# A change to a kernel

A Trainium2 kernel in Tile. Each change is traced through the code before it is run; then its result is given, and at the end why.

## The inputs

From the reference program:

~~~python
kernel_name = 'mk_conv_seq_d2_conv_nhwc64_633ae2'
~~~

The reference program's inputs, by name, type and shape:

~~~text
x: float32 [8, 128, 128, 64]
L0_conv_w_q: float32 [64, 8]
L0_conv_b_q: float32 [8]
L0_conv_w_k: float32 [64, 8]
L0_conv_b_k: float32 [8]
L0_conv_w_v: float32 [64, 64]
L0_conv_b_v: float32 [64]
L0_conv_gamma: float32 [1]
L1_conv_g1: float32 [64]
L1_conv_b1: float32 [64]
L1_conv_g2: float32 [64]
L1_conv_b2: float32 [64]
L1_conv_w_te: float32 [64, 128]
L1_conv_b_te: float32 [128]
L1_conv_w_fc: float32 [256, 256]
L1_conv_b_fc: float32 [256]
L1_conv_w_tp: float32 [128, 64]
L1_conv_b_tp: float32 [64]
L1_conv_w_fe: float32 [64, 128]
L1_conv_b_fe: float32 [128]
L1_conv_w_dw: float32 [3, 3, 1, 128]
L1_conv_b_dw: float32 [128]
L1_conv_w_fp: float32 [128, 64]
L1_conv_b_fp: float32 [64]
~~~

## The kernel

This version passes the check below.

~~~python
from contextlib import ExitStack
import numpy as np
import concourse.bass as bass
import concourse.tile as tile
from concourse import mybir
from concourse._compat import with_exitstack
from concourse.masks import make_identity
F32 = mybir.dt.float32
BF16 = mybir.dt.bfloat16
I32 = mybir.dt.int32
AF = mybir.ActivationFunctionType
ALU = mybir.AluOpType
AX = mybir.AxisListType
PSUM = bass.MemoryType.PSUM
DRAM = bass.MemoryType.DRAM
P = 128
C = 64
D8 = 8
HID = 128
R = 32
NBLK = P // R
NEG = -1.0e30
EPS = 1e-3
GROUPS = [[0, 64]] + [list(range(k, min(k + 4, 64))) for k in range(1, 64, 4)]
CH = 8
LN = 16
def dft_tables():
    n = np.arange(P)
    kw = np.arange(64)
    ang = 2.0 * np.pi * (np.outer(n, kw) % P) / P
    rw = np.stack([np.cos(ang), -np.sin(ang)], axis=2)
    rw[:, 0, 1] = np.where(n % 2 == 0, 1.0, -1.0)
    rw = rw.reshape(P, P)
    full = 2.0 * np.pi * (np.outer(n, n) % P) / P
    cos, sin = np.cos(full), np.sin(full)
    k = np.arange(64)
    back = 2.0 * np.pi * (np.outer(k, n) % P) / P
    re = 2.0 * np.cos(back) / P
    re[0] = 1.0 / P
    im = -2.0 * np.sin(back) / P
    im[0] = np.where(n % 2 == 0, 1.0, -1.0) / P
    idw = np.concatenate([re, im], axis=0)
    out = np.concatenate([rw, cos, sin, -sin, cos / P, sin / P, -sin / P, idw], axis=1)
    return np.ascontiguousarray(out.astype(np.float32))
TBL_W = 8 * P
def attention(tc, nc, x, w_q, b_q, w_k, b_k, w_v, b_v, gamma, x2):
    NB = x.shape[0]
    with ExitStack() as ctx:
        const = ctx.enter_context(tc.tile_pool(name="a_const", bufs=1))
        xpool = ctx.enter_context(tc.tile_pool(name="a_x", bufs=8))
        p2 = ctx.enter_context(tc.tile_pool(name="a_p2", bufs=2))
        p4 = ctx.enter_context(tc.tile_pool(name="a_p4", bufs=4))
        ps = ctx.enter_context(tc.tile_pool(name="a_ps", bufs=4, space=PSUM))
        ident = const.tile([P, P], F32, tag="ident", name="ident")
        make_identity(nc, ident)
        identb = const.tile([P, P], BF16, tag="identb", name="identb")
        nc.vector.tensor_copy(identb, ident)
        negb = const.tile([P, P], BF16, tag="negb", name="negb")
        nc.vector.tensor_scalar_mul(negb, ident, NEG)
        wq = const.tile([P, 32], F32, tag="wq", name="wq")
        wk = const.tile([P, 32], F32, tag="wk", name="wk")
        bq = const.tile([P, 1], F32, tag="bq", name="bq")
        bk = const.tile([P, 8], F32, tag="bk", name="bk")
        wv = const.tile([P, C], F32, tag="wv", name="wv")
        bv = const.tile([P, C], F32, tag="bv", name="bv")
        gam = const.tile([P, 1], F32, tag="gam", name="gam")
        nc.gpsimd.memset(wq, 0.0)
        nc.gpsimd.memset(wk, 0.0)
        nc.gpsimd.memset(bq, 0.0)
        bk1 = const.tile([P, 1], F32, tag="bk1", name="bk1")
        nc.gpsimd.memset(bk1, 0.0)
        nc.sync.dma_start(out=gam, in_=gamma.unsqueeze(0).to_broadcast([P, 1]))
        for s in range(2):
            nc.sync.dma_start(out=wq[64 * s : 64 * s + 64, 0:D8], in_=w_q)
            nc.sync.dma_start(out=wk[64 * s : 64 * s + 64, 0:D8], in_=w_k)
            nc.sync.dma_start(out=wv[64 * s : 64 * s + 64, :], in_=w_v)
        nc.sync.dma_start(out=bv, in_=b_v.unsqueeze(0).to_broadcast([P, C]))
        for q in range(4):
            nc.sync.dma_start(out=bq[32 * q : 32 * q + D8, :], in_=b_q.unsqueeze(1))
            nc.sync.dma_start(out=bk1[32 * q : 32 * q + D8, :], in_=b_k.unsqueeze(1))
        nc.vector.tensor_copy(bk, bk1.to_broadcast([P, 8]))
        for q in range(4):
            nc.sync.dma_start(out=bk[32 * q + D8 : 32 * q + 2 * D8, :], in_=ident[0:D8, 0:D8])
        nc.vector.tensor_scalar_mul(wv, wv, gam)
        nc.vector.tensor_scalar_mul(bv, bv, gam)
        yh = const.tile([P, P, C + 1], F32, tag="yh", name="yh")
        vbuf = []
        for n in range(3):
            v = const.tile([P, R, C + 1], F32, tag="v%d" % n, name="v")
            nc.gpsimd.memset(v[:, :, C : C + 1], 1.0)
            vbuf.append(v)
        mbuf = []
        for n in range(3):
            m = const.tile([P, 4, 32], F32, tag="m%d" % n, name="m")
            nc.gpsimd.memset(m, 0.0)
            mbuf.append(m)
        class Block:
            def __init__(self, n, xb):
                self.xb = xb
                self.pad = mbuf[n % 3]
                self.mneg = self.pad[:, :, D8 : 2 * D8]
                self.v = vbuf[n % 3]
                self.qt = p2.tile([P, 8, P], F32, tag="qt", name="qt")
                self.kt = p2.tile([P, 8, P], F32, tag="kt", name="kt")
                self.att = {}
            def turn(self):
                self.xts = []
                for t in range(2):
                    tp = ps.tile([P, 8, P], F32, tag="ps", name="tp")
                    for j in range(8):
                        r = 2 * (8 * t + j)
                        nc.tensor.transpose(
                            tp[:, j, :], self.xb[:, r : r + 2, :].rearrange("p s c -> p (s c)"), ident
                        )
                    xt = p4.tile([P, 8, P], F32, tag="xt", name="xt", bufs=3)
                    nc.scalar.copy(xt, tp)
                    self.xts.append(xt)
            def queries(self):
                for w_, t_ in ((wq, self.qt), (wk, self.kt)):
                    pq = ps.tile([P, 2, 4, P], F32, tag="ps", name="pq")
                    for q in range(4):
                        for s in range(2):
                            rows = slice(64 * s, 64 * s + 64)
                            nc.tensor.matmul(
                                pq[32 * q : 32 * q + 32, s, :, :], lhsT=w_[rows, :],
                                rhs=self.xts[q // 2][rows, 4 * (q % 2) : 4 * (q % 2) + 4, :],
                                start=True, stop=True,
                            )
                    dst = t_.rearrange("p (j s) w -> p s j w", s=2)
                    if w_ is wq:
                        nc.scalar.activation(dst, pq, AF.Identity, bias=bq)
                    else:
                        b_ = bk.rearrange("p (j s) -> p s j", s=2).unsqueeze(3).to_broadcast([P, 2, 4, P])
                        nc.vector.tensor_tensor(dst, pq, b_, ALU.add)
            def values(self, t):
                vps = ps.tile([P, 2, 8, C], F32, tag="ps", name="vps")
                for j in range(8):
                    for z in (slice(0, 64), slice(64, 128)):
                        for s in range(2):
                            rows = slice(64 * s, 64 * s + 64)
                            nc.tensor.matmul(
                                vps[z, s, j, :], lhsT=self.xts[t][rows, j, z], rhs=wv[rows, :], start=True, stop=True
                            )
                nc.vector.tensor_tensor(
                    self.v[:, 16 * t : 16 * t + 16, 0:C].rearrange("p (j s) c -> p s j c", s=2), vps,
                    bv.unsqueeze(1).unsqueeze(1).to_broadcast([P, 2, 8, C]), ALU.add,
                )
            def shift(self, mt):
                nc.tensor.transpose(mt, self.pad.rearrange("p q i -> p (q i)"), ident)
                nc.vector.tensor_tensor(self.qt, self.qt, mt.unsqueeze(1).to_broadcast([P, 8, P]), ALU.add)
            def attend(self, a, k, y, extra=None):
                yp = ps.tile([P, 2, 512], F32, tag="ps", name="yp")
                yq = yp[:, :, 0 : 4 * (C + 1)].rearrange("p q (j c) -> p q j c", c=C + 1)
                att = self.att.pop((a, k))
                for q in range(2):
                    for j in range(4):
                        r = 16 * k + 8 * q + 4 * a + j
                        for z in (slice(0, 64), slice(64, 128)):
                            nc.tensor.matmul(
                                yq[z, q, j, :], lhsT=att[:, q, j, z], rhs=self.v[:, r, :], start=True, stop=True
                            )
                if extra is not None:
                    extra(yp)
                dst = y.rearrange("p (k q a j) c -> p k q a j c", k=2, q=2, a=2)[:, k, :, a, :, :]
                nc.scalar.copy(dst, yq)
        def energies(a, k, new, old, masked):
            jobs = []
            if new is not None:
                e1 = ps.tile([P, 2, 4, P], F32, tag="ps", name="e1")
                jobs += [(e1, q, 2 * k + q, new.qt, new.kt, False) for q in range(2)]
            if old is not None:
                e2 = ps.tile([P, 2, 4, P], F32, tag="ps", name="e2")
                jobs += [(e2, q, 2 * (1 - k) + q, old.kt, old.qt, masked) for q in range(2)]
                if masked:
                    for q in range(2):
                        nc.tensor.matmul(
                            e2[:, q, :, :], lhsT=negb, rhs=identb.unsqueeze(1).to_broadcast([P, 4, P]),
                            start=True, stop=False,
                        )
            for j in range(4):
                for e, q, quad, left, right, msk in jobs:
                    rows = slice(32 * quad, 32 * quad + 32)
                    nc.tensor.matmul(
                        e[:, q, j, :], lhsT=left[rows, 4 * a + j, :], rhs=right[rows, 4 * a + j, :],
                        start=not msk, stop=j == 3 or not msk,
                    )
            if new is not None:
                nc.vector.tensor_reduce(
                    new.mneg[:, 2 * k : 2 * k + 2, 4 * a : 4 * a + 4],
                    e1, AX.X, ALU.max, negate=True,
                )
            if old is not None:
                att = p4.tile([P, 2, 4, P], F32, tag="att", name="att", bufs=5)
                nc.scalar.activation(att, e2, AF.Exp)
                old.att[a, 1 - k] = att
        tasks = [(b, way, blk) for b in range(NB) for way in "HW" for blk in range(NBLK)]
        loaded = {}
        state = {}
        img = {}
        later = []
        class Image:
            pass
        def fetch(n):
            if n >= len(tasks):
                return
            b, way, blk = tasks[n]
            xb = loaded[n] = xpool.tile([P, R, C], F32, tag="xb", name="xb")
            lo = blk * R
            if way == "H":
                nc.sync.dma_start(out=xb, in_=x[b, :, lo : lo + R, :])
            else:
                nc.sync.dma_start(out=xb, in_=x[b, lo : lo + R, :, :].rearrange("h w c -> w h c"))
        def begin(n):
            b, way, blk = tasks[n]
            if way == "H":
                if blk == 0:
                    o = img[b] = Image()
                    o.mh = p2.tile([P, P], F32, tag="mh", name="mh")
                    o.mdt = p2.tile([P, 2, P], F32, tag="mdt", name="mdt")
            state[n] = Block(n, loaded.pop(n))
        def target(n):
            b, way, blk = tasks[n]
            o = img[b]
            if way == "H":
                state[n].y = yh[:, blk * R : blk * R + R, :]
            else:
                state[n].y = p2.tile([P, R, C + 1], F32, tag="yw", name="yw", bufs=3)
        def factors(n):
            b, way, blk = tasks[n]
            s, o = state[n], img[b]
            if way == "H":
                nc.vector.tensor_copy(o.mh[:, blk * R : blk * R + R].rearrange("p (q i) -> p q i", q=4), s.mneg)
                return
            mh, mw = o.mdt[:, 0, blk * R : blk * R + R].rearrange("p (q i) -> p q i", q=4), s.mneg
            t = s.t = p2.tile([P, 5, R], F32, tag="tsm", name="tsm")
            nc.gpsimd.tensor_tensor(t[:, 0, :].rearrange("p (q i) -> p q i", q=4), mh, mw, ALU.subtract)
            nc.scalar.activation(t[:, 1, :], t[:, 0, :], AF.Relu)
            nc.scalar.activation(t[:, 2, :], t[:, 0, :], AF.Relu, scale=-1.0)
            nc.scalar.activation(t[:, 1:3, :], t[:, 1:3, :], AF.Exp, scale=-1.0)
        def merge(n):
            b, way, blk = tasks[n]
            s = state.pop(n)
            o = img[b]
            if way == "H":
                if blk == NBLK - 1:
                    tp = ps.tile([P, 2, 512], F32, tag="ps", name="tpm")
                    nc.tensor.transpose(tp[:, 0, 0:P], o.mh, ident)
                    nc.tensor.transpose(tp[:, 1, 0:P], yh[:, :, C], ident)
                    nc.scalar.copy(o.mdt, tp[:, :, 0:P])
                    later.extend((lambda c0=c0: across(o, c0)) for c0 in range(0, C, 8))
                return
            later.append(lambda: divide(s, o, blk))
            later.extend((lambda i=i: combine(s, o, blk, i)) for i in range(0, R, 8))
            later.append(lambda: nc.gpsimd.dma_start(out=x2[b][:, blk * R : blk * R + R, :], in_=s.xb))
        def across(o, c0):
            tp = ps.tile([P, 8, P], F32, tag="ps", name="tpy")
            for c in range(8):
                nc.tensor.transpose(tp[:, c, :], yh[:, :, c0 + c], ident)
            nc.scalar.copy(yh[:, :, c0 : c0 + 8], tp.rearrange("p c h -> p h c"))
        def divide(s, o, blk):
            y, t = s.y, s.t
            dh, dw = o.mdt[:, 1, blk * R : blk * R + R], y[:, :, C]
            nc.gpsimd.tensor_tensor(t[:, 3, :], dh, t[:, 1, :], ALU.mult)
            nc.gpsimd.tensor_tensor(t[:, 4, :], dw, t[:, 2, :], ALU.mult)
            nc.gpsimd.tensor_tensor(t[:, 0, :], t[:, 3, :], t[:, 4, :], ALU.add)
            nc.vector.reciprocal(t[:, 0, :], t[:, 0, :])
            nc.gpsimd.tensor_tensor(
                t[:, 1:3, :], t[:, 1:3, :], t[:, 0, :].unsqueeze(1).to_broadcast([P, 2, R]), ALU.mult
            )
        def combine(s, o, blk, i):
            xv = s.xb[:, i : i + 8, :]
            for k, part in ((1, yh[:, blk * R + i : blk * R + i + 8, 0:C]), (2, s.y[:, i : i + 8, 0:C])):
                nc.gpsimd.tensor_tensor(
                    part, part, s.t[:, k, i : i + 8].unsqueeze(2).to_broadcast([P, 8, C]), ALU.mult
                )
                nc.gpsimd.tensor_tensor(xv, xv, part, ALU.add)
        def flush(n):
            for _ in range(n):
                if later:
                    later.pop(0)()
        for n in range(3):
            fetch(n)
        N = len(tasks)
        E = mybir.EngineType
        with tc.manual_schedule(engines={E.PE, E.Activation, E.DVE, E.Pool}):
            for n in range(-1, N + 1):
                fetch(n + 4)
                new = old = last = None
                masked = False
                if n + 1 < N:
                    begin(n + 1)
                    new = state[n + 1]
                    new.turn()
                if 0 <= n < N:
                    old = state[n]
                    masked = tasks[n][1] == "H"
                    moved = lambda yp: old.shift(yp[:, 0, 384:512])
                if n >= 1:
                    last = state[n - 1]
                    last.attend(1, 1, last.y, moved if old is not None else None)
                elif old is not None:
                    moved(ps.tile([P, 2, 512], F32, tag="ps", name="mt"))
                if new is not None:
                    new.queries()
                flush(1)
                if last is not None:
                    last.attend(1, 0, last.y)
                    merge(n - 1)
                if old is not None:
                    factors(n)
                if new is not None:
                    new.values(0)
                flush(2)
                if new is not None or old is not None:
                    for k in range(2):
                        energies(0, k, new, old, masked)
                flush(1)
                if new is not None:
                    new.values(1)
                flush(2)
                if old is not None:
                    target(n)
                    old.attend(0, 1, old.y)
                    old.attend(0, 0, old.y)
                flush(1)
                if new is not None or old is not None:
                    for k in range(2):
                        energies(1, k, new, old, masked)
                flush(2)
            flush(len(later))
def mixer(tc, nc, x2, tbl, prm, out):
    NB = out.shape[0]
    (g1, b1, g2, b2, w_te, b_te, w_fc, b_fc, w_tp, b_tp, w_fe, b_fe, w_dw, b_dw, w_fp, b_fp) = prm
    HW = float(P * P)
    with ExitStack() as ctx:
        const = ctx.enter_context(tc.tile_pool(name="m_const", bufs=1))
        ps_f = ctx.enter_context(tc.tile_pool(name="m_psf", bufs=2, space=PSUM))
        ps_m = ctx.enter_context(tc.tile_pool(name="m_psm", bufs=4, space=PSUM))
        ident = const.tile([P, P], F32, tag="ident", name="m_ident")
        make_identity(nc, ident)
        tb = const.tile([P, TBL_W], F32, tag="tb", name="tb")
        nc.sync.dma_start(out=tb, in_=tbl)
        rw, cos, sin, nsin, cosn, sinn, nsinn, idw = (tb[:, P * i : P * i + P] for i in range(8))
        wplus = const.tile([P, 2 * HID], F32, tag="wplus", name="wplus")
        wminus = const.tile([P, 2 * HID], F32, tag="wminus", name="wminus")
        dc = const.tile([1, 2 * HID], F32, tag="dc", name="dc")
        bfc = const.tile([P, 2], F32, tag="bfc", name="bfc")
        wtp = const.tile([P, C], F32, tag="wtp", name="wtp")
        wtpn = const.tile([P, C], F32, tag="wtpn", name="wtpn")
        btp = const.tile([1, C], F32, tag="btp", name="btp")
        e0 = const.tile([1, P], F32, tag="e0", name="e0")
        wfe = const.tile([P, 2, HID], F32, tag="wfe", name="wfe")
        bfe = const.tile([P, 1], F32, tag="bfe", name="bfe")
        wdw = const.tile([P, 9], F32, tag="wdw", name="wdw")
        bdw = const.tile([P, 1], F32, tag="bdw", name="bdw")
        wfp = const.tile([P, C], F32, tag="wfp", name="wfp")
        bfp = const.tile([P, C], F32, tag="bfp", name="bfp")
        with tc.tile_pool(name="m_prep", bufs=1) as prep:
            wte = prep.tile([C, HID], F32, tag="wte", name="wte")
            wfc = prep.tile([P, 2, 2 * HID], F32, tag="wfc", name="wfc")
            col = prep.tile([C, 4], F32, tag="col", name="col")
            bte = prep.tile([P, 1], F32, tag="bte", name="bte")
            bfe0 = prep.tile([P, 1], F32, tag="bfe0", name="bfe0")
            wfr = prep.tile([C, HID], F32, tag="wfr", name="wfr")
            nc.sync.dma_start(out=wte, in_=w_te)
            nc.sync.dma_start(out=wfc, in_=w_fc.rearrange("(s p) d -> p s d", p=P))
            for n, v in enumerate((g1, b1, g2, b2)):
                nc.sync.dma_start(out=col[:, n : n + 1], in_=v.unsqueeze(1))
            nc.sync.dma_start(out=bte, in_=b_te.unsqueeze(1))
            nc.sync.dma_start(out=bfe0, in_=b_fe.unsqueeze(1))
            nc.sync.dma_start(out=wfr, in_=w_fe)
            nc.sync.dma_start(out=bfc, in_=b_fc.rearrange("(s p) -> p s", p=P))
            nc.sync.dma_start(out=wtp, in_=w_tp)
            nc.sync.dma_start(out=btp, in_=b_tp.unsqueeze(0))
            nc.sync.dma_start(out=wdw, in_=w_dw.rearrange("a b o d -> d (a b o)"))
            nc.sync.dma_start(out=bdw, in_=b_dw.unsqueeze(1))
            nc.sync.dma_start(out=wfp, in_=w_fp)
            nc.sync.dma_start(out=bfp, in_=b_fp.unsqueeze(0).to_broadcast([P, C]))
            nc.gpsimd.memset(wfe, 0.0)
            cen = prep.tile([C, C], F32, tag="cen", name="cen")
            nc.vector.tensor_scalar(cen, ident[0:C, 0:C], -1.0 / C, None, ALU.add)
            nc.gpsimd.memset(e0, 0.0)
            nc.gpsimd.memset(e0[:, 0:1], HW)
            nc.vector.tensor_scalar_mul(wtpn, wtp, -0.5)
            nc.vector.tensor_scalar_mul(wtp, wtp, 0.5)
            pv = ps_m.tile([P, 2], F32, tag="mm", name="pv")
            nc.tensor.matmul(pv[:, 0:1], lhsT=wte, rhs=col[:, 1:2], start=True, stop=True)
            nc.tensor.matmul(pv[:, 1:2], lhsT=wfr, rhs=col[:, 3:4], start=True, stop=True)
            u = prep.tile([P, 1], F32, tag="u", name="u")
            nc.vector.tensor_scalar(u, pv[:, 0:1], bte, HW, ALU.add, ALU.mult)
            nc.vector.tensor_scalar(bfe, pv[:, 1:2], bfe0, None, ALU.add)
            nc.vector.tensor_scalar_mul(wfr, wfr, col[:, 2:3])
            pf = ps_m.tile([P, HID], F32, tag="mm", name="pf")
            for s in range(2):
                nc.tensor.matmul(pf[64 * s : 64 * s + 64, :], lhsT=cen, rhs=wfr, start=True, stop=True)
                nc.vector.tensor_copy(wfe[64 * s : 64 * s + 64, s, :], pf[64 * s : 64 * s + 64, :])
            pd = ps_m.tile([1, 2 * HID], F32, tag="mm", name="pd")
            nc.tensor.matmul(pd, lhsT=u, rhs=wfc[:, 0, :], start=True, stop=True)
            nc.vector.tensor_copy(dc, pd)
            nc.vector.tensor_scalar_mul(wte, wte, col[:, 0:1])
            pt = ps_m.tile([P, C], F32, tag="mm", name="pt")
            nc.tensor.matmul(pt, lhsT=wte, rhs=cen, start=True, stop=True)
            wtt = prep.tile([P, C], F32, tag="wtt", name="wtt")
            nc.vector.tensor_copy(wtt, pt)
            pw = ps_m.tile([P, 2 * HID], F32, tag="mm", name="pw")
            for s in range(2):
                nc.tensor.matmul(
                    pw[64 * s : 64 * s + 64, :], lhsT=wtt, rhs=wfc[:, s, :], start=True, stop=True
                )
            nc.vector.tensor_copy(wplus, pw)
            nc.vector.tensor_copy(wminus[0:64, :], pw[0:64, :])
            nc.vector.tensor_scalar_mul(wminus[64:128, :], pw[64:128, :], -1.0)
        xp = ctx.enter_context(tc.tile_pool(name="m_x", bufs=2))
        big = ctx.enter_context(tc.tile_pool(name="m_big", bufs=2))
        p2 = ctx.enter_context(tc.tile_pool(name="m_p2", bufs=2))
        def statistics(st, x, h):
            rows = x[:, h : h + LN, :]
            sq = p2.tile([P, LN, C], F32, tag="sq", name="sq")
            nc.scalar.activation(sq, rows, AF.Square)
            nc.vector.tensor_reduce(st[:, 0, h : h + LN], rows, AX.X, ALU.add)
            nc.vector.tensor_reduce(st[:, 1, h : h + LN], sq, AX.X, ALU.add)
        def root(st, lo, hi):
            s, q, t = (st[:, n, lo:hi] for n in range(3))
            nc.vector.tensor_tensor(t, s, s, ALU.mult)
            nc.vector.tensor_scalar(q, q, 1.0 / C, EPS, ALU.mult, ALU.add)
            nc.vector.scalar_tensor_tensor(out=q, in0=t, scalar=-1.0 / (C * C), in1=q, op0=ALU.mult, op1=ALU.add)
            nc.vector.tensor_single_scalar(t.bitcast(I32), q.bitcast(I32), 1, op=ALU.logical_shift_right)
            nc.vector.tensor_scalar(s.bitcast(I32), t.bitcast(I32), -1, 0x5F3759DF, ALU.mult, ALU.add)
            nc.vector.tensor_scalar_mul(q, q, -0.5)
            for _ in range(3):
                nc.vector.tensor_tensor(t, s, s, ALU.mult)
                nc.vector.tensor_tensor(t, t, q, ALU.mult)
                nc.vector.scalar_tensor_tensor(out=s, in0=t, scalar=1.5, in1=s, op0=ALU.add, op1=ALU.mult)
            return s
        images = {}
        def load(b):
            x = xp.tile([P, P, C], F32, tag="x1", name="x1")
            for h in range(0, P, 32):
                nc.sync.dma_start(out=x[:, h : h + 32, :], in_=x2[b][:, h : h + 32, :])
            images[b] = {"x": x}
        def measure(b):
            load(b)
            im = images[b]
            im["st"] = p2.tile([P, 3, P], F32, tag="st1", name="st1")
            yield
            for h in range(0, P, LN):
                statistics(im["st"], im["x"], h)
                yield
            root(im["st"], 0, P)
            yield
        def scale(b):
            im = images[b]
            xn = im["xn"] = big.tile([P, C, P], F32, tag="big", name="xn")
            for h in range(0, P, LN):
                nc.gpsimd.tensor_tensor(
                    xn[:, :, h : h + LN].rearrange("p c h -> p h c"), im["x"][:, h : h + LN, :],
                    im["st"][:, 0, h : h + LN].unsqueeze(2).to_broadcast([P, LN, C]), ALU.mult,
                )
                yield
        def along_w(b):
            im = images[b]
            im["at"] = big.tile([P, P, C], F32, tag="big", name="at")
            for c0 in range(0, C, 4):
                aps = ps_m.tile([P, 4, P], F32, tag="mm", name="aps")
                for c in range(4):
                    nc.tensor.matmul(aps[:, c, :], lhsT=im["xn"][:, c0 + c, :], rhs=rw, start=True, stop=True)
                dst = im["at"][:, :, c0 : c0 + 4].rearrange("p k c -> p c k")
                if (c0 // 4) % 2:
                    nc.scalar.copy(dst, aps)
                else:
                    nc.vector.tensor_copy(dst, aps)
                if c0 % 8 == 4:
                    yield
        def along_h(im, g):
            at = im["at"].rearrange("p (k t) c -> p k t c", t=2)
            fps = ps_m.tile([P, 4, P], F32, tag="mm", name="fps")
            for n, k in enumerate(g):
                if k % 64 == 0:
                    a = at[:, 0, k // 64, :]
                    nc.tensor.matmul(fps[0:64, n, :], lhsT=a, rhs=cos, start=True, stop=True)
                    nc.tensor.matmul(fps[64:128, n, :], lhsT=a, rhs=nsin, start=True, stop=True)
                    continue
                re, im_ = at[:, k, 0, :], at[:, k, 1, :]
                nc.tensor.matmul(fps[0:64, n, :], lhsT=re, rhs=cos, start=True, stop=False)
                nc.tensor.matmul(fps[64:128, n, :], lhsT=im_, rhs=cos, start=True, stop=False)
                nc.tensor.matmul(fps[0:64, n, :], lhsT=im_, rhs=sin, start=False, stop=True)
                nc.tensor.matmul(fps[64:128, n, :], lhsT=re, rhs=nsin, start=False, stop=True)
            f = p2.tile([P, 4, P], F32, tag="f", name="f")
            nc.scalar.copy(f[:, 0 : len(g), :], fps[:, 0 : len(g), :])
            return f
        def channels(g, f):
            n = len(g) * P
            fv = f.rearrange("p k h -> p (k h)")[:, 0:n]
            gs = []
            for half in range(2):
                ps = ps_f.tile([P, 2, 512], F32, tag="fc", name="fcps")
                cols = slice(half * HID, half * HID + HID)
                for sgn, w in enumerate((wplus, wminus)):
                    mean = g[0] == 0
                    nc.tensor.matmul(ps[:, sgn, 0:n], lhsT=w[:, cols], rhs=fv, start=True, stop=not mean)
                    if mean:
                        nc.tensor.matmul(
                            ps[:, sgn, 0:1], lhsT=dc[:, cols], rhs=ident[0:1, 0:1], start=False, stop=True
                        )
                gl = p2.tile([P, 2, 512], F32, tag="gl%d" % half, name="gl")
                nc.scalar.activation(gl[:, :, 0:n], ps[:, :, 0:n], AF.Gelu, bias=bfc[:, half : half + 1])
                nc.gpsimd.tensor_tensor(
                    gl[:, 0, 0:n], gl[:, 0, 0:n], gl[:, 1, 0:n], ALU.add if half == 0 else ALU.subtract
                )
                gs.append(gl)
            return gs
        def project(im, g, gr, gi):
            gps = ps_m.tile([P, 4, 2, C], F32, tag="mm", name="gps")
            halves = [(slice(64 * z, 64 * z + 64), 64 * z) for z in range(2)]
            if g[0] == 0:
                parts = (
                    (0, gr, 0, wtp, True, False), (0, gi, P, wtpn, False, False), (0, None, 0, btp, False, True),
                    (1, gi, 0, wtp, True, False), (1, gr, P, wtp, False, True),
                )
                for t, src, o, w, first, last in parts:
                    for z, zo in halves:
                        a = e0[:, z] if src is None else src[:, 0, o + zo : o + zo + 64]
                        nc.tensor.matmul(gps[z, 0, t, :], lhsT=a, rhs=w, start=first, stop=last)
                k0, n = 0, 1
            else:
                k0, n = g[0], len(g)
                for j in range(n):
                    for t, src in enumerate((gr, gi)):
                        for z, zo in halves:
                            o = j * P + zo
                            nc.tensor.matmul(
                                gps[z, j, t, :], lhsT=src[:, 0, o : o + 64], rhs=wtp, start=True, stop=True
                            )
            if "gt" not in im:
                im["gt"] = big.tile([P, C, 2, 64], F32, tag="big", name="gt")
            nc.scalar.copy(im["gt"][:, :, :, k0 : k0 + n].rearrange("p c t k -> p k t c"), gps[:, 0:n, :, :])
        def middle(b):
            im = images[b]
            pend_fc, pend_tp = None, None
            for g in GROUPS + [None, None]:
                nxt = (g, along_h(im, g)) if g is not None else None
                if pend_tp is not None:
                    gg, (gr, gi) = pend_tp
                    project(im, gg, gr, gi)
                pend_tp = (pend_fc[0], channels(*pend_fc)) if pend_fc is not None else None
                pend_fc = nxt
                yield
        def back(b):
            im = images[b]
            ahead = None
            for c0 in list(range(0, C, 4)) + [None]:
                nxt = (c0, inverse_h(im["gt"], c0)) if c0 is not None else None
                if ahead is not None:
                    inverse_w(im["x"], *ahead)
                ahead = nxt
                yield
        def inverse_h(gt, c0):
            yps = ps_m.tile([P, 4, P], F32, tag="mm", name="yps")
            for c in range(4):
                gr, gi = gt[:, c0 + c, 0, :], gt[:, c0 + c, 1, :]
                nc.tensor.matmul(yps[0:64, c, :], lhsT=gr, rhs=cosn, start=True, stop=False)
                nc.tensor.matmul(yps[64:128, c, :], lhsT=gi, rhs=cosn, start=True, stop=False)
                nc.tensor.matmul(yps[0:64, c, :], lhsT=gi, rhs=nsinn, start=False, stop=True)
                nc.tensor.matmul(yps[64:128, c, :], lhsT=gr, rhs=sinn, start=False, stop=True)
            ys = p2.tile([P, 4, P], F32, tag="ys", name="ys")
            nc.scalar.copy(ys, yps)
            return ys
        def inverse_w(x, c0, ys):
            dps = ps_m.tile([P, 4, P], F32, tag="mm", name="dps")
            nc.tensor.matmul(
                dps.rearrange("p c h -> p (c h)"), lhsT=idw, rhs=ys.rearrange("p c h -> p (c h)"),
                start=True, stop=True,
            )
            xv = x[:, :, c0 : c0 + 4].rearrange("p h c -> p c h")
            nc.vector.tensor_tensor(xv, dps, xv, ALU.add)
        def mlp(b):
            x = images.pop(b)["x"]
            st = p2.tile([P, 3, P], F32, tag="st2", name="st2", bufs=1)
            def expand(k, prev):
                xc = p2.tile([P, CH, C], F32, tag="xc", name="xc")
                rows = slice(k * CH, k * CH + CH)
                nc.gpsimd.tensor_tensor(
                    xc, x[:, rows, :], st[:, 0, rows].unsqueeze(2).to_broadcast([P, CH, C]), ALU.mult
                )
                tp = ps_m.tile([P, 4, P], F32, tag="mm", name="tpn")
                for j in range(4):
                    nc.tensor.transpose(
                        tp[:, j, :], xc[:, 2 * j : 2 * j + 2, :].rearrange("p s c -> p (s c)"), ident
                    )
                xt = p2.tile([P, 4, P], F32, tag="xtn", name="xtn")
                nc.scalar.copy(xt, tp)
                h2 = p2.tile([P, CH + 3, P + 2], F32, tag="h2", name="h2")
                nc.gpsimd.memset(h2[:, :, 0:1], 0.0)
                nc.gpsimd.memset(h2[:, :, P + 1 : P + 2], 0.0)
                if k == 0:
                    nc.gpsimd.memset(h2[:, 0:2, :], 0.0)
                else:
                    nc.scalar.copy(h2[:, 0:2, 1 : P + 1], prev[:, CH : CH + 2, 1 : P + 1])
                if k == P // CH - 1:
                    nc.gpsimd.memset(h2[:, CH + 2 : CH + 3, :], 0.0)
                for s in range(2):
                    hp = ps_m.tile([P, 4, P], F32, tag="mm", name="hp")
                    nc.tensor.matmul(
                        hp.rearrange("p j w -> p (j w)"), lhsT=wfe[:, s, :],
                        rhs=xt.rearrange("p j w -> p (j w)"), start=True, stop=True,
                    )
                    nc.scalar.activation(
                        h2[:, 2 : CH + 2, :].rearrange("p (j s) w -> p s j w", s=2)[:, s, :, 1 : P + 1],
                        hp, AF.Identity, bias=bfe,
                    )
                return h2
            def shrink(k, h2):
                last = k == P // CH - 1
                for i0, i1 in ([(1, CH)] if k == 0 else [(0, CH), (CH, CH + 1)] if last else [(0, CH)]):
                    n = i1 - i0
                    r0 = k * CH - 1 + i0
                    acc = p2.tile([P, CH, P], F32, tag="acc", name="acc")
                    av = acc[:, 0:n, :]
                    for t in range(9):
                        dy, dx = t // 3, t % 3
                        src = h2[:, i0 + dy : i1 + dy, dx : dx + P]
                        if t == 0:
                            nc.scalar.activation(av, src, AF.Identity, bias=bdw, scale=wdw[:, 0:1])
                        else:
                            nc.vector.scalar_tensor_tensor(
                                out=av, in0=src, scalar=wdw[:, t : t + 1], in1=av, op0=ALU.mult, op1=ALU.add
                            )
                    nc.scalar.activation(av, av, AF.Gelu)
                    op = ps_m.tile([P, CH, C], F32, tag="mm", name="op")
                    for i in range(n):
                        for z in (slice(0, 64), slice(64, 128)):
                            nc.tensor.matmul(op[z, i, :], lhsT=acc[:, i, z], rhs=wfp, start=True, stop=True)
                    ot = p2.tile([P, CH, C], F32, tag="ot", name="ot")
                    nc.gpsimd.tensor_tensor(
                        ot[:, 0:n, :], x[:, r0 : r0 + n, :], bfp.unsqueeze(1).to_broadcast([P, n, C]), ALU.add
                    )
                    nc.vector.tensor_tensor(ot[:, 0:n, :], op[:, 0:n, :], ot[:, 0:n, :], ALU.add)
                    nc.sync.dma_start(
                        out=out[b, r0 : r0 + n, :, :].rearrange("h w c -> w h c"), in_=ot[:, 0:n, :]
                    )
            def norm(j):
                for h in range(32 * j, 32 * j + 32, LN):
                    statistics(st, x, h)
                root(st, 32 * j, 32 * j + 32)
            norm(0)
            yield
            prev = expand(0, None)
            yield
            for k in range(P // CH):
                if k % 4 == 0 and k < 12:
                    norm(k // 4 + 1)
                h2 = expand(k + 1, prev) if k + 1 < P // CH else None
                shrink(k, prev)
                prev = h2
                yield
        def beside(main, side):
            gen, n = main
            other, m = side
            done = 0
            for i, _ in enumerate(gen):
                while done < (i + 1) * m // n:
                    next(other, None)
                    done += 1
            return other
        def finish(gen):
            for _ in gen:
                pass
        finish(measure(0))
        finish(scale(0))
        for b in range(NB + 1):
            side = mlp(b - 1) if b > 0 else iter(())
            if b == NB:
                finish(side)
                break
            beside((along_w(b), 8), (side, 2))
            beside((middle(b), 19), (side, 16))
            finish(side)
            norms = []
            if b + 1 < NB:
                norms = [measure(b + 1), scale(b + 1)]
            def both():
                for n in norms:
                    yield from n
            rest = both()
            beside((back(b), 17), (rest, 18))
            finish(rest)
@with_exitstack
def attention_mixer_kernel(ctx: ExitStack, tc: tile.TileContext, x, w_q, b_q, w_k, b_k, w_v, b_v, gamma, *rest):
    nc = tc.nc
    *prm, tbl, out = rest
    NB = x.shape[0]
    dram = ctx.enter_context(tc.tile_pool(name="dram", bufs=1, space=DRAM))
    x2 = [dram.tile([P, P, C], F32, tag="x2_%d" % b, name="x2_%d" % b) for b in range(NB)]
    attention(tc, nc, x, w_q, b_q, w_k, b_k, w_v, b_v, gamma, x2)
    mixer(tc, nc, x2, tbl, prm, out)
_INS = [
    "x", "L0_conv_w_q", "L0_conv_b_q", "L0_conv_w_k", "L0_conv_b_k", "L0_conv_w_v", "L0_conv_b_v", "L0_conv_gamma",
    "L1_conv_g1", "L1_conv_b1", "L1_conv_g2", "L1_conv_b2", "L1_conv_w_te", "L1_conv_b_te", "L1_conv_w_fc",
    "L1_conv_b_fc", "L1_conv_w_tp", "L1_conv_b_tp", "L1_conv_w_fe", "L1_conv_b_fe", "L1_conv_w_dw", "L1_conv_b_dw",
    "L1_conv_w_fp", "L1_conv_b_fp",
]
def build(inputs):
    import concourse.bacc as bacc
    nc = bacc.Bacc("TRN2", target_bir_lowering=False, num_devices=1)
    arrays, args = {}, []
    named = [(n, inputs[n]) for n in _INS] + [("dft", dft_tables())]
    for name, a in named:
        a = np.ascontiguousarray(a)
        arrays[f"in_{name}_dram"] = a
        args.append(nc.dram_tensor(f"in_{name}_dram", a.shape, mybir.dt.from_np(a.dtype), kind="ExternalInput").ap())
    args.append(nc.dram_tensor("out_0_dram", inputs["x"].shape, F32, kind="ExternalOutput").ap())
    with tile.TileContext(nc) as tc:
        attention_mixer_kernel(tc, *args)
    return nc, arrays
def kernel(**inputs):
    from concourse.bass_utils import run_bass_kernel_spmd
    nc, arrays = build(inputs)
    r = run_bass_kernel_spmd(nc, [arrays], core_ids=[0])
    return r.results[0]["out_0_dram"]
~~~

## The check

Each version is built for the chip and then run in the instruction-level simulator with its race detector on. The run must end, and the outputs must be finite and agree with the reference within bounds. A version can fail by a data race, a semaphore race, a deadlock, NaN or inf, wrong values, a read of memory that it has not written, or a refusal by the build. The simulator fills memory that was never written with NaN and refuses most reads of bytes that still belong to an earlier tile. Tile gives a tile its slot at its first write; tiles of one tag take their slots in the order in which the code first writes them, while other ready work may be reordered; a deadlock over slots is found when the kernel is built. The race detector takes semaphore waits and drains, with what follows from them, as order. Queue order serves between TensorE's matmuls and transposes, except in the row-tile case below; on another engine it does not order a compute instruction's write after an earlier compute instruction's read, whatever the distance. It also counts as data races, when nothing orders them, two engines on one PSUM bank and 32-partition quadrant, reads included; two matmuls from different row tiles of one tiling mode into one bank and quadrant; and two Pool instructions in which different Q7 cores both read or both write the same 16 partitions, the cores being counted from each operand's start partition. A wait on an engine's compute instruction covers its earlier compute instructions. Most reads of SBUF or PSUM bytes last written under another tensor's name are refused, padding included.

## Change 1, to the kernel above

~~~diff
--- before.py
+++ after.py
@@ -334,8 +334,8 @@
     HW = float(P * P)
     with ExitStack() as ctx:
         const = ctx.enter_context(tc.tile_pool(name="m_const", bufs=1))
-        ps_f = ctx.enter_context(tc.tile_pool(name="m_psf", bufs=2, space=PSUM))
-        ps_m = ctx.enter_context(tc.tile_pool(name="m_psm", bufs=4, space=PSUM))
+        ps_c = ctx.enter_context(tc.tile_pool(name="m_psc", bufs=1, space=PSUM))
+        ps_m = ctx.enter_context(tc.tile_pool(name="m_psm", bufs=6, space=PSUM))
         ident = const.tile([P, P], F32, tag="ident", name="m_ident")
         make_identity(nc, ident)
         tb = const.tile([P, TBL_W], F32, tag="tb", name="tb")
@@ -349,7 +349,13 @@
         wtpn = const.tile([P, C], F32, tag="wtpn", name="wtpn")
         btp = const.tile([1, C], F32, tag="btp", name="btp")
         e0 = const.tile([1, P], F32, tag="e0", name="e0")
-        wfe = const.tile([P, 2, HID], F32, tag="wfe", name="wfe")
+        wfe = const.tile([P, HID], F32, tag="wfe", name="wfe")
+        wlow = const.tile([P, HID], F32, tag="wlow", name="wlow")
+        wupp = const.tile([P, HID], F32, tag="wupp", name="wupp")
+        wout = const.tile([P, HID], F32, tag="wout", name="wout")
+        edge = const.tile([1, 2, HID], F32, tag="edge", name="edge")
+        ones = const.tile([1, P], F32, tag="ones", name="ones")
+        nc.gpsimd.memset(ones, 1.0)
         bfe = const.tile([P, 1], F32, tag="bfe", name="bfe")
         wdw = const.tile([P, 9], F32, tag="wdw", name="wdw")
         bdw = const.tile([P, 1], F32, tag="bdw", name="bdw")
@@ -376,7 +382,11 @@
             nc.sync.dma_start(out=bdw, in_=b_dw.unsqueeze(1))
             nc.sync.dma_start(out=wfp, in_=w_fp)
             nc.sync.dma_start(out=bfp, in_=b_fp.unsqueeze(0).to_broadcast([P, C]))
-            nc.gpsimd.memset(wfe, 0.0)
+            wrow = prep.tile([P, 3, HID], F32, tag="wrow", name="wrow")
+            for n in range(3):
+                nc.sync.dma_start(
+                    out=wrow[:, n, :], in_=w_dw[n, 1, :, :].to_broadcast([P, HID])
+                )
             cen = prep.tile([C, C], F32, tag="cen", name="cen")
             nc.vector.tensor_scalar(cen, ident[0:C, 0:C], -1.0 / C, None, ALU.add)
             nc.gpsimd.memset(e0, 0.0)
@@ -393,7 +403,19 @@
             pf = ps_m.tile([P, HID], F32, tag="mm", name="pf")
             for s in range(2):
                 nc.tensor.matmul(pf[64 * s : 64 * s + 64, :], lhsT=cen, rhs=wfr, start=True, stop=True)
-                nc.vector.tensor_copy(wfe[64 * s : 64 * s + 64, s, :], pf[64 * s : 64 * s + 64, :])
+            nc.vector.tensor_copy(wfe, pf)
+            lo, hi = slice(0, 64), slice(64, 128)
+            for w, rows, n in ((wlow, lo, 1), (wlow, hi, 2), (wupp, lo, 0), (wupp, hi, 1), (wout, lo, 2), (wout, hi, 0)):
+                nc.vector.tensor_tensor(w[rows, :], wfe[rows, :], wrow[rows, n, :], ALU.mult)
+            bm = prep.tile([P, 3], F32, tag="bm", name="bm")
+            nc.vector.tensor_scalar(bm, wdw[:, 1:9:3], bfe, None, ALU.mult)
+            for n in range(3):
+                nc.vector.tensor_tensor(bdw, bdw, bm[:, n : n + 1], ALU.add)
+            nc.vector.tensor_scalar_mul(bm, bm, -1.0)
+            for n in range(2):
+                pe = ps_m.tile([1, HID], F32, tag="mm", name="pe")
+                nc.tensor.matmul(pe, lhsT=bm[:, 2 * n : 2 * n + 1], rhs=ident, start=True, stop=True)
+                nc.vector.tensor_copy(edge[:, n, :], pe)
             pd = ps_m.tile([1, 2 * HID], F32, tag="mm", name="pd")
             nc.tensor.matmul(pd, lhsT=u, rhs=wfc[:, 0, :], start=True, stop=True)
             nc.vector.tensor_copy(dc, pd)
@@ -415,7 +437,7 @@
         p2 = ctx.enter_context(tc.tile_pool(name="m_p2", bufs=2))
         def statistics(st, x, h):
             rows = x[:, h : h + LN, :]
-            sq = p2.tile([P, LN, C], F32, tag="sq", name="sq")
+            sq = p2.tile([P, LN, C], F32, tag="kb4", name="sq", bufs=3)
             nc.scalar.activation(sq, rows, AF.Square)
             nc.vector.tensor_reduce(st[:, 0, h : h + LN], rows, AX.X, ALU.add)
             nc.vector.tensor_reduce(st[:, 1, h : h + LN], sq, AX.X, ALU.add)
@@ -493,17 +515,15 @@
             fv = f.rearrange("p k h -> p (k h)")[:, 0:n]
             gs = []
             for half in range(2):
-                ps = ps_f.tile([P, 2, 512], F32, tag="fc", name="fcps")
+                gl = p2.tile([P, 2, 512], F32, tag="gl%d" % half, name="gl")
                 cols = slice(half * HID, half * HID + HID)
                 for sgn, w in enumerate((wplus, wminus)):
+                    ps = ps_m.tile([P, 512], F32, tag="mm", name="fcps")
                     mean = g[0] == 0
-                    nc.tensor.matmul(ps[:, sgn, 0:n], lhsT=w[:, cols], rhs=fv, start=True, stop=not mean)
+                    nc.tensor.matmul(ps[:, 0:n], lhsT=w[:, cols], rhs=fv, start=True, stop=not mean)
                     if mean:
-                        nc.tensor.matmul(
-                            ps[:, sgn, 0:1], lhsT=dc[:, cols], rhs=ident[0:1, 0:1], start=False, stop=True
-                        )
-                gl = p2.tile([P, 2, 512], F32, tag="gl%d" % half, name="gl")
-                nc.scalar.activation(gl[:, :, 0:n], ps[:, :, 0:n], AF.Gelu, bias=bfc[:, half : half + 1])
+                        nc.tensor.matmul(ps[:, 0:1], lhsT=dc[:, cols], rhs=ident[0:1, 0:1], start=False, stop=True)
+                    nc.scalar.activation(gl[:, sgn, 0:n], ps[:, 0:n], AF.Gelu, bias=bfc[:, half : half + 1])
                 nc.gpsimd.tensor_tensor(
                     gl[:, 0, 0:n], gl[:, 0, 0:n], gl[:, 1, 0:n], ALU.add if half == 0 else ALU.subtract
                 )
@@ -587,45 +607,70 @@
                     nc.tensor.transpose(
                         tp[:, j, :], xc[:, 2 * j : 2 * j + 2, :].rearrange("p s c -> p (s c)"), ident
                     )
-                xt = p2.tile([P, 4, P], F32, tag="xtn", name="xtn")
-                nc.scalar.copy(xt, tp)
+                xt = p2.tile([P, 5, P], F32, tag="xtn", name="xtn")
+                nc.scalar.copy(xt[:, 1:5, :], tp)
+                if k == 0:
+                    nc.gpsimd.memset(xt[:, 0, :], 0.0)
+                else:
+                    nc.gpsimd.tensor_copy(xt[:, 0, :], prev[1][:, 4, :])
                 h2 = p2.tile([P, CH + 3, P + 2], F32, tag="h2", name="h2")
                 nc.gpsimd.memset(h2[:, :, 0:1], 0.0)
                 nc.gpsimd.memset(h2[:, :, P + 1 : P + 2], 0.0)
                 if k == 0:
                     nc.gpsimd.memset(h2[:, 0:2, :], 0.0)
                 else:
-                    nc.scalar.copy(h2[:, 0:2, 1 : P + 1], prev[:, CH : CH + 2, 1 : P + 1])
+                    nc.scalar.copy(h2[:, 0:2, 1 : P + 1], prev[0][:, CH : CH + 2, 1 : P + 1])
                 if k == P // CH - 1:
                     nc.gpsimd.memset(h2[:, CH + 2 : CH + 3, :], 0.0)
+                hps = [ps_m.tile([P, 4, P], F32, tag="mm", name="hp") for _ in range(2)]
                 for s in range(2):
-                    hp = ps_m.tile([P, 4, P], F32, tag="mm", name="hp")
-                    nc.tensor.matmul(
-                        hp.rearrange("p j w -> p (j w)"), lhsT=wfe[:, s, :],
-                        rhs=xt.rearrange("p j w -> p (j w)"), start=True, stop=True,
-                    )
+                    rows = slice(64 * s, 64 * s + 64)
+                    nc.tensor.matmul(hps[s], lhsT=wfe[rows, :], rhs=xt[rows, 1:5, :], start=True, stop=True)
+                for s in range(2):
                     nc.scalar.activation(
                         h2[:, 2 : CH + 2, :].rearrange("p (j s) w -> p s j w", s=2)[:, s, :, 1 : P + 1],
-                        hp, AF.Identity, bias=bfe,
+                        hps[s], AF.Identity, bias=bfe,
                     )
-                return h2
-            def shrink(k, h2):
+                return h2, xt
+            def middle_taps(cps, xt, k):
+                lo, hi = slice(0, 64), slice(64, 128)
+                nc.tensor.matmul(cps[:, 0, :, :], lhsT=wupp, rhs=xt[:, 0:4, :], start=True, stop=False)
+                nc.tensor.matmul(cps[:, 1, :, :], lhsT=wlow, rhs=xt[:, 1:5, :], start=True, stop=False)
+                if k == 0:
+                    nc.tensor.matmul(cps[:, 1, 0, :], lhsT=edge[:, 0, :], rhs=ones, start=False, stop=False)
+                nc.tensor.matmul(cps[:, 0, :, :], lhsT=wout[lo, :], rhs=xt[lo, 1:5, :], start=False, stop=True)
+                nc.tensor.matmul(cps[:, 1, :, :], lhsT=wout[hi, :], rhs=xt[hi, 0:4, :], start=False, stop=True)
+            def shrink(k, prev):
+                h2, xt = prev
                 last = k == P // CH - 1
                 for i0, i1 in ([(1, CH)] if k == 0 else [(0, CH), (CH, CH + 1)] if last else [(0, CH)]):
                     n = i1 - i0
                     r0 = k * CH - 1 + i0
-                    acc = p2.tile([P, CH, P], F32, tag="acc", name="acc")
-                    av = acc[:, 0:n, :]
-                    for t in range(9):
-                        dy, dx = t // 3, t % 3
-                        src = h2[:, i0 + dy : i1 + dy, dx : dx + P]
-                        if t == 0:
-                            nc.scalar.activation(av, src, AF.Identity, bias=bdw, scale=wdw[:, 0:1])
-                        else:
+                    cps = ps_c.tile([P, 2, CH // 2, P], F32, tag="cv", name="cps")
+                    acc = p2.tile([P, CH, P], F32, tag="kb4", name="acc", bufs=3)
+                    if i0 < CH:
+                        middle_taps(cps, xt, k)
+                        parts = [(i, slice(i // 2, CH // 2)) for i in ((2, 1) if k == 0 else (0, 1))]
+                    else:
+                        nc.tensor.matmul(cps[:, 0, 0, :], lhsT=wupp, rhs=xt[:, 4, :], start=True, stop=False)
+                        nc.tensor.matmul(cps[:, 0, 0, :], lhsT=edge[:, 1, :], rhs=ones, start=False, stop=True)
+                        parts = [(CH, slice(0, 1))]
+                    for i, sl in parts:
+                        cv = cps[:, i % 2, sl, :]
+                        end = i1 if i % 2 == (i1 - 1) % 2 else i1 - 1
+                        for t in (0, 2, 3, 5, 6, 8):
+                            dy, dx = t // 3, t % 3
                             nc.vector.scalar_tensor_tensor(
-                                out=av, in0=src, scalar=wdw[:, t : t + 1], in1=av, op0=ALU.mult, op1=ALU.add
+                                out=cv, in0=h2[:, i + dy : end + dy : 2, dx : dx + P], scalar=wdw[:, t : t + 1],
+                                in1=cv, op0=ALU.mult, op1=ALU.add,
                             )
-                    nc.scalar.activation(av, av, AF.Gelu)
+                    if n == CH:
+                        nc.scalar.activation(
+                            acc.rearrange("p (j s) w -> p s j w", s=2), cps, AF.Gelu, bias=bdw
+                        )
+                    else:
+                        for i, sl in parts:
+                            nc.scalar.activation(acc[:, i - i0 : n : 2, :], cps[:, i % 2, sl, :], AF.Gelu, bias=bdw)
                     op = ps_m.tile([P, CH, C], F32, tag="mm", name="op")
                     for i in range(n):
                         for z in (slice(0, 64), slice(64, 128)):
~~~

### Trace

1. Hunks in order.
 - Pools: `ps_f` (2 slots of 2 banks) goes. `ps_c` has 1 slot, and `ps_m` grows from 4 to 6 slots.
 - Constants: `wfe` shrinks to [P, HID]. `wlow`, `wupp`, `wout`, `edge` and `ones` are new.
 - Prep: `wrow` is loaded by three broadcast DMAs. `bm` is computed, `bdw` is altered in place, and `edge` is filled through the PSUM tiles `pe`.
 - `sq` and `acc` share tag `kb4`, bufs=3.
 - `channels`: one bank per sign under tag `mm`.
 - `expand`: `xt` has 5 columns and two `hp` tiles are taken; it returns `(h2, xt)`.
 - `shrink`: TensorE forms the dx=1 taps in `cps`, VectorE adds six taps in PSUM, and Gelu takes `bdw` as bias.

2. PSUM space. `cps` is 2*4*128*4 = 4096 B, or 2 banks in one slot. The largest `mm` tile is 2048 B, so six slots take 6 banks. The sum is 8 of 8. The only `ps_f` user was `channels`, which is rewritten.

3. SBUF space. A rough total of the mixer is near the limit, so the difference is taken in bytes. Const: -512 (`wfe`) + 1536 (three weights) + 1024 (`edge`) + 512 (`ones`) = +2560. Work pool: `sq` and `acc` were 2*4096 each and are now 3*4096 together, -4096; `xtn` grows by 2*512 = +1024. Net is -512. `prep` gains about 1.5 KiB but closes before `m_x` and `m_big` open, so it does not add to the later peak.

4. Prep values. `w_dw[n, 1, :, :]` is [1,128] and broadcasts to 128 rows, so `wrow[:, n, :]` holds tap (dy=n, dx=1). `wdw[:, 1:9:3]` picks columns 1, 4, 7, the same taps by channel. `bfe` is written before `bm`. `pf` gets both 64-partition halves before `tensor_copy(wfe, pf)`. `bdw` becomes b + bfe*(w1+w4+w7), and then `bm` is negated. `pe` is bm column 0 or 2 transposed through `ident`, [128,1] by [128,128] giving [1,128]. Every byte of `wlow`, `wupp` and `wout` is covered by the six products; both inputs of each start on the same partition, so no mixed-quadrant pair arises.

5. Tap mapping. `xt[:, 1+j]` holds rows 8k+2j (low) and 8k+2j+1 (high); `xt[:, 0]` holds 8k-2 and 8k-1 from the previous column 4. Even output i=2j is row 8k-1+2j: `wupp` on `xt[:, j]` gives taps 0 and 1, and `wout[lo]` = tap 2 on `xt[lo, 1+j]` is row 8k+2j. Odd output is row 8k+2j: `wlow` gives taps 1 and 2 from `xt[:, 1+j]`, and `wout[hi]` = tap 0 on `xt[hi, j]` is row 8k-1+2j. All match the old `h2` window.

6. Borders. At k=0, row 0 lacks tap 0: `xt[:, 0]` is zeroed, and `edge[:, 0]` = -bfe*w1 removes the bias from `cps[:, 1, 0]`. At k=15 the second part is row 127: `wupp` on `xt[:, 4]` (rows 126, 127) plus `edge[:, 1]` = -bfe*w7. Right in both cases.

7. Slices by hand.
 - k=0: parts are (2, 1:4) and (1, 0:4) with i1=8. For i=2, end=7, rows 2,4,6, three against three. For i=1, end=8, rows 1,3,5,7. Gelu targets are acc 1,3,5 and 0,2,4,6 with n=7.
 - k=7: i=0, end=7, rows 0,2,4,6; i=1 gives 1,3,5,7. With dy=2 the last row is 9, which exists.
 - k=15, tail: i=8, i1=9, end=9, and dy=2 reads row 10, zeroed by the memset.
 The element counts agree everywhere. Does Gelu read unwritten `cps`? With n=8 all eight columns are written; the tail reads only `cps[:, 0, 0:1]`.

8. Accumulation flags. Each bank opens with `start=True` over every column later accumulated, and one group at a time uses a bank. In the tail, only column 0 of bank 0 is opened and used. VectorE rewrites the values after the last matmul, so `has_written` does not matter to it.

9. Row tiles. Could `wout[lo]` and `wout[hi]` meet in one bank? The first goes to bank 0 and the second to bank 1. The two `hp` matmuls go to two separate tiles. The remaining case is k=0, bank 1: `edge` is K=1 at partition 0, then `wout[hi]` is K=64 at partition 64, same bytes. These are different row sizes, hence not two row tiles of one tiling mode, which is what the conflict rule names. Whether queue order is held to serve between them is less plain, since their array rows are disjoint. This stays the main residual risk.

10. Operand legality. `scalar_tensor_tensor` has `h2` in SBUF and `cv` in PSUM: the Trainium skill's PSUM page allows one PSUM tensor input per VectorE instruction and 4-byte writes, and both hold. The in-place operands coincide exactly. Pool's new copy and memset touch only SBUF, starting at partition 0, so each core keeps its partitions.

11. Slots. Does a second `cps` deadlock? Its first write waits for the first tile's Gelu, which depends only on earlier code. `xtn` has two slots: `expand(k+2)` reuses the slot of `xt` k after `shrink(k)` issued its last reads. In `kb4` no other tile is first written between an `acc` and its Gelu, and each `sq` is consumed at once. `mm` needs two `hp` tiles together, out of six, and each `fcps` is read right away.

12. Cross-engine order. TensorE completes `cps`, then VectorE, then ScalarE, all on the same tile; Tile serialises same-bank pairs of two engines within a tensor. `xt[:, 0]` is written by Pool and read by TensorE through a tracked dependency. In `channels`, each fcps bank has one writer and then one reader, and Pool combines the two `gl` halves afterwards.

13. Weighing. No fault is found in indices, borders, space or slots. The riskiest new access is the k=0 `edge` matmul followed by `wout[hi]` into `cps[:, 1, 0, :]`; `lhsT=edge[:, 0, :]` with one row against 64 rows puts them in different tiling modes. The forecast is a pass, with a small chance of a race report there.

Verdict before the run: it passes the check (chance of passing: 82 in 100).

### Result

The version passed the check. It also gave the right result on a Trainium2 chip.

## Why change 1 passed

A near version failed with a data race:

~~~text
PsumBankConflict: PSUM bank conflict (core 0): PE WRITE(cps_21233) and the earlier PE WRITE(cps_21233) both use PSUM bank 1, partitions 0-31, and nothing orders them: the earlier instruction is PE instruction #16486 and engine PE is only synchronized with PE instructions through #16478. PSUM collision: two Tensor Engine matmuls from different row tiles (stationary operands at SBUF partitions 64 and 0, tiling mode 64x128) write the same PSUM bank quadrant (partitions 0-127 and 0-127) without ordering. The PE array runs different row tiles of one tiling mode concurrently; on trn2 this is NRT error 1004 (PSUM_COLLISION) at 4 or more fp32 columns per matmul and silently wrong sums at 1-2 columns [cut]
~~~

From that version to this one:

~~~diff
--- before.py
+++ after.py
@@ -634,27 +634,11 @@
                 return h2, xt
             def middle_taps(cps, xt, k):
-                def pair(g, up, start=False):
-                    i, o = (4 * g, 2 * g) if up else (4 * g + 1, 2 * g + 1)
-                    nc.tensor.matmul(
-                        cps[:, i : 4 * g + 4 : 2, :], lhsT=wupp if up else wlow, rhs=xt[:, o : o + 2, :],
-                        start=start, stop=False,
-                    )
-                def single(g, up, last):
-                    i, o = (4 * g, 2 * g + 1) if up else (4 * g + 1, 2 * g)
-                    rows = slice(0, 64) if up else slice(64, 128)
-                    nc.tensor.matmul(
-                        cps[:, i : 4 * g + 4 : 2, :], lhsT=wout[rows, :], rhs=xt[rows, o : o + 2, :],
-                        start=False, stop=last,
-                    )
-                pair(0, True, True)
-                pair(0, False)
-                pair(1, True, True)
+                lo, hi = slice(0, 64), slice(64, 128)
+                nc.tensor.matmul(cps[:, 0, :, :], lhsT=wupp, rhs=xt[:, 0:4, :], start=True, stop=False)
+                nc.tensor.matmul(cps[:, 1, :, :], lhsT=wlow, rhs=xt[:, 1:5, :], start=True, stop=False)
                 if k == 0:
-                    nc.tensor.matmul(cps[:, 1, :], lhsT=edge[:, 0, :], rhs=ones, start=False, stop=False)
-                single(0, True, False)
-                single(1, False, False)
-                pair(1, False)
-                single(1, True, True)
-                single(0, False, True)
+                    nc.tensor.matmul(cps[:, 1, 0, :], lhsT=edge[:, 0, :], rhs=ones, start=False, stop=False)
+                nc.tensor.matmul(cps[:, 0, :, :], lhsT=wout[lo, :], rhs=xt[lo, 1:5, :], start=False, stop=True)
+                nc.tensor.matmul(cps[:, 1, :, :], lhsT=wout[hi, :], rhs=xt[hi, 0:4, :], start=False, stop=True)
             def shrink(k, prev):
                 h2, xt = prev
@@ -663,20 +647,29 @@
                     n = i1 - i0
                     r0 = k * CH - 1 + i0
-                    cps = ps_c.tile([P, CH, P], F32, tag="cv", name="cps")
+                    cps = ps_c.tile([P, 2, CH // 2, P], F32, tag="cv", name="cps")
+                    acc = p2.tile([P, CH, P], F32, tag="kb4", name="acc", bufs=3)
                     if i0 < CH:
                         middle_taps(cps, xt, k)
-                        cv = cps[:, i0:i1, :]
+                        parts = [(i, slice(i // 2, CH // 2)) for i in ((2, 1) if k == 0 else (0, 1))]
                     else:
-                        cv = cps[:, 0:1, :]
-                        nc.tensor.matmul(cps[:, 0, :], lhsT=wupp, rhs=xt[:, 4, :], start=True, stop=False)
-                        nc.tensor.matmul(cps[:, 0, :], lhsT=edge[:, 1, :], rhs=ones, start=False, stop=True)
-                    for t in (0, 2, 3, 5, 6, 8):
-                        dy, dx = t // 3, t % 3
-                        nc.vector.scalar_tensor_tensor(
-                            out=cv, in0=h2[:, i0 + dy : i1 + dy, dx : dx + P], scalar=wdw[:, t : t + 1], in1=cv,
-                            op0=ALU.mult, op1=ALU.add,
+                        nc.tensor.matmul(cps[:, 0, 0, :], lhsT=wupp, rhs=xt[:, 4, :], start=True, stop=False)
+                        nc.tensor.matmul(cps[:, 0, 0, :], lhsT=edge[:, 1, :], rhs=ones, start=False, stop=True)
+                        parts = [(CH, slice(0, 1))]
+                    for i, sl in parts:
+                        cv = cps[:, i % 2, sl, :]
+                        end = i1 if i % 2 == (i1 - 1) % 2 else i1 - 1
+                        for t in (0, 2, 3, 5, 6, 8):
+                            dy, dx = t // 3, t % 3
+                            nc.vector.scalar_tensor_tensor(
+                                out=cv, in0=h2[:, i + dy : end + dy : 2, dx : dx + P], scalar=wdw[:, t : t + 1],
+                                in1=cv, op0=ALU.mult, op1=ALU.add,
+                            )
+                    if n == CH:
+                        nc.scalar.activation(
+                            acc.rearrange("p (j s) w -> p s j w", s=2), cps, AF.Gelu, bias=bdw
                         )
-                    acc = p2.tile([P, CH, P], F32, tag="kb4", name="acc", bufs=3)
-                    nc.scalar.activation(acc[:, 0:n, :], cv, AF.Gelu, bias=bdw)
+                    else:
+                        for i, sl in parts:
+                            nc.scalar.activation(acc[:, i - i0 : n : 2, :], cps[:, i % 2, sl, :], AF.Gelu, bias=bdw)
                     op = ps_m.tile([P, CH, C], F32, tag="mm", name="op")
                     for i in range(n):
~~~

The place that could most easily break is `middle_taps`, where the half-height products with `wout` accumulate beside the full-height ones. Here `cps` is split by row parity: `wout[lo, :]` writes only `cps[:, 0, :, :]`, one 2048 B bank, and `wout[hi, :]` writes only `cps[:, 1, :, :]`, the other. So the row tiles at partitions 0 and 64, both of 64 rows, never share a bank.

The near version kept rows in plain order and strode by 2 inside each bank. Its group 0 (rows 0 to 3) took `single(0, True, False)` from rows 0 to 63 and `single(0, False, True)` from rows 64 to 127; group 1 likewise took `single(1, False, False)` and `single(1, True, True)`. Its message names bank 1, stationary operands at partitions 64 and 0, and tiling mode 64x128. That order, 64 first and 0 later, fits group 1, so that pair is the likely one. Different output columns did not help, because the rule goes by bank and quadrant. The rule stands in the check's text, the message and the Trainium skill's PSUM page.

At k=0 the one-row `edge` product and `wout[hi, :]` do share bank 1. The run passed with that; the rule names row tiles of one tiling mode, and one row against 64 is likely another mode.

The trace in hindsight. The forecast was right. Step 9 decided it: `wout[lo]` goes to bank 0 and `wout[hi]` to bank 1, which is what the near version lacked. Its doubt on `edge` then `wout[hi]` is settled for this kernel by the checker's pass and, separately, by the right result on the chip.

Step 11 is true but loosely put in "In `kb4` no other tile is first written between an `acc` and its Gelu". In `shrink` the VectorE taps write `cps`, and the Gelu itself is the first write of `acc`, so the statement holds trivially. The slot conclusion stands.

Recounted and right: 8 PSUM banks, +2560 B in const, -4096 B and +1024 B in the work pool, net -512 B. Step 3's "about 1.5 KiB" for `prep` is 1536 B of `wrow` plus the small `bm`.

To carry over. When half-height matmuls (64 rows, starting at partitions 0 and 64) of one tiling mode are added to an accumulation, list for each the PSUM bank and quadrants it writes: the two row tiles need different banks or quadrants or an ordering between them, and disjoint columns of one bank and quadrant are not enough.
